# A change to a kernel

A Trainium2 kernel in raw Bass. Each change is traced through the code before it is run; then its result is given, and at the end why.

## The inputs

The reference program's inputs, by name, type and shape:

~~~text
L0_attn_x: float32 [8, 256, 256]
L0_attn_Wq: float32 [256, 2048]
L0_attn_bq: float32 [2048]
L0_attn_Wk: float32 [256, 512]
L0_attn_bk: float32 [512]
L0_attn_Wv: float32 [256, 512]
L0_attn_bv: float32 [512]
L0_attn_Wo: float32 [2048, 256]
L0_attn_bo: float32 [256]
L0_ffn_router_w: float32 [64, 256]
L0_ffn_w1: float32 [64, 96, 256]
L0_ffn_v1: float32 [64, 96, 256]
L0_ffn_w2: float32 [64, 96, 256]
~~~

## The kernel

This version passes the check below. Parts that the changes do not touch are left out, as marked.

~~~python
import concourse.bass as bass
from concourse import mybir
from contextlib import ExitStack, contextmanager
import numpy as np
B, S, D = 8, 256, 256
P = 128
T = B * S
TILES = T // P
KD = D // P
H, DH, KV = 16, 128, 4
G = H // KV
E, TOPK, F, C = 64, 8, 96, 32
EG = 4
GROUPS = E // EG
ROW = D + E
BLOCKS = 4
BT = T // BLOCKS
EPS = 1e-5
SCALE = 1.0 / float(np.sqrt(DH))
LOWEST = -3.0e38
WORK_PER_BLOCK = KV * (G + 1) + KD + KV * 4 + 4
SPLITS = KD + 2 + 2
class Tally:
    def __init__(self, sem):
        self.sem, self.fixed, self.turn = sem, 0, None
    def add(self, n=1):
        self.fixed += n
        return self.now()
    def now(self, back=0):
        value = self.fixed - back
        return value if self.turn is None else self.turn + value
@contextmanager
def turns(engine, count, rates):
    with engine.Fori(0, count) as i:
        before = [t.fixed for t, _ in rates]
        for t, per in rates:
            t.turn = i * per
        yield i
        for (t, per), was in zip(rates, before):
            assert t.fixed - was == per, (t.fixed - was, per)
    for t, per in rates:
        t.fixed += per * (count - 1)
        t.turn = None
def macaron_kernel(nc, x_in, wq_in, bq_in, wk_in, bk_in, wv_in, bv_in, wo_in, bo_in, router_in, up_in, down_in, out):
    f32, f32r, i32, u32 = mybir.dt.float32, mybir.dt.float32r, mybir.dt.int32, mybir.dt.uint32
    ALU, ACT, AX = mybir.AluOpType, mybir.ActivationFunctionType, mybir.AxisListType
    ds = bass.ds
    table = nc.dram_tensor("token_table", (T + 1, ROW), f32).ap()
    ctx = ExitStack()
    with ctx:
        def sem(name):
            return ctx.enter_context(nc.semaphore(name))
        def sb(stack, name, shape, dt=f32):
            return stack.enter_context(nc.sbuf_tensor(name, shape, dt))
        x = sb(ctx, "x", [P, TILES, D])
        ident = sb(ctx, "ident", [P, P])
# ... lines 57 to 62 left out
        bv = sb(ctx, "bv", [P, KV])
# ... lines 64 to 71 left out
        wq = [sb(ctx, f"wq_{n}", [P, KD, H * DH], f32r) for n in ("hi", "lo")]
        wk = [sb(ctx, f"wk_{n}", [P, KD, KV * DH], f32r) for n in ("hi", "lo")]
        wv = [sb(ctx, f"wv_{n}", [P, KD, KV * DH], f32r) for n in ("hi", "lo")]
        wo = [sb(ctx, f"wo_{n}", [P, H, D], f32r) for n in ("hi", "lo")]
# ... lines 76 to 109 left out
        with ExitStack() as attention:
            xn4 = sb(attention, "xn4", [P, 4, D])
            xT = [sb(attention, f"xT_{n}", [P, KD, BT], f32r) for n in ("hi", "lo")]
            q = [sb(attention, f"q_{n}", [P, 2, G, BT], f32r) for n in ("hi", "lo")]
            k = [sb(attention, f"k_{n}", [P, 2, BT], f32r) for n in ("hi", "lo")]
            v = [sb(attention, f"v_{n}", [P, 4, KV * DH], f32r) for n in ("hi", "lo")]
            probs = sb(attention, "probs", [P, 2, 4, S])
            probsT = [sb(attention, f"probsT_{n}", [P, 2, 2, S], f32r) for n in ("hi", "lo")]
            o = [sb(attention, f"o_{n}", [P, G, 2, S], f32r) for n in ("hi", "lo")]
            yT = sb(attention, "yT", [P, KD, BT])
            negmax = sb(attention, "negmax", [P, 2, 4])
            rowsum = sb(attention, "rowsum", [P, 2, 4])
            rowinv = sb(attention, "rowinv", [P, 2, 4])
        bank = [ctx.enter_context(nc.psum_tensor(f"bank{n}", [P, 512], f32)) for n in range(8)]
        scores_ps, probsT_ps, work_ps, out_ps = bank[0:2], bank[2:4], bank[4:6], bank[6:8]
# ... lines 125 to 173 left out
        xn4_ready = sem("xn4_ready")
        work_ready = sem("work_ready")
        work_high = sem("work_high")
        work_taken = sem("work_taken")
        scores_ready = sem("scores_ready")
        negmax_ready = sem("negmax_ready")
        exp_ready = sem("exp_ready")
        probs_ready = sem("probs_ready")
        probsT_raw = sem("probsT_raw")
        probsT_high = sem("probsT_high")
        probsT_taken = sem("probsT_taken")
        y_raw = sem("y_raw")
        yT_ready = sem("yT_ready")
        y_ready = sem("y_ready")
        y_taken = sem("y_taken")
        attention_done = sem("attention_done")
        def fills(n, last):
            kv, r = divmod(n, 4)
            if last and kv == KV - 1:
                return []
            more = [] if last or n != 11 else [("xT", 0), ("xT", 1)]
            return [[("k", 0), ("q", 0)], [("q", 1), ("q", 2)], [("q", 3)], more][r]
        block = ctx.enter_context(nc.Block())
        @block.sync
        def _(sp):
            for n in range(4):
                sp.dma_start(x[:, 4 * n:4 * n + 4, :],
                             x_in[512 * n:512 * n + 512, :].rearrange("(a p) d -> p a d", p=P)).then_inc(x_loaded[n], 16)
            for dst, src in ((router_w, router_in), (bq, bq_in), (bk, bk_in), (bv, bv_in), (bo, bo_in)):
                sp.dma_start(dst[:], src).then_inc(small_loaded, 16)
            xn_seen, weights_seen = Tally(xn_ready), Tally(weights_ready)
            ups_seen, downs_seen = Tally(up_done), Tally(down_done)
            def load_up(g, slot):
                sp.dma_start(up_w[:, slot, :, :, :], up_in[ds(g * P, P), :].rearrange(
                    "p (j k f) -> p j k f", j=EG, k=KD)).then_inc(up_loaded[slot], 16)
            def load_down(g, slot):
                sp.dma_start(down_w[:, slot, :, :], down_in[ds(g * F, F), :].rearrange(
                    "f (j d) -> f j d", j=EG)).then_inc(down_loaded[slot], 16)
            def expert_layer():
                for g in range(4):
                    load_up(g, g)
                for g in range(2):
                    load_down(g, g)
                rows = table[0:T, :].rearrange("(h p b) e -> h p b e", h=2, p=P)
                for n in range(4):
                    sp.wait_ge(xn_ready, xn_seen.add(4))
                    for half in range(2):
                        sp.dma_start(rows[half, :, 2 * n:2 * n + 2, 0:D],
                                     xn[:, 4 * n + half:4 * n + half + 3:2, :]).then_inc(table_written, 16)
                sp.wait_ge(weights_ready, weights_seen.add())
                for half in range(2):
                    sp.dma_start(rows[half, :, :, D:ROW],
                                 expw[:, half:TILES:2, :]).then_inc(table_written, 16)
                with turns(sp, 3, [(ups_seen, 4), (downs_seen, 4)]) as i:
                    for u in range(4):
                        sp.wait_ge(up_done, ups_seen.add())
                        load_up(i * 4 + u + 4, u)
                        sp.wait_ge(down_done, downs_seen.add())
                        load_down(i * 4 + u + 2, u % 2)
                ups_seen.add(4)
                for u in range(2):
                    sp.wait_ge(down_done, downs_seen.add())
                    load_down(14 + u, u)
                downs_seen.add(2)
            expert_layer()
            sp.wait_ge(attention_done, 1)
            expert_layer()
            final_seen = Tally(x_final)
            final_seen.add(TILES)
            with turns(sp, TILES // 2, [(final_seen, 2)]) as i:
                for u in range(2):
                    sp.wait_ge(x_final, final_seen.add())
                    sp.dma_start(out[ds(i * 2 * P + u * P, P), :],
                                 x[:, ds(i * 2 + u, 1), :].rearrange("p a d -> p (a d)")).then_inc(out_stored, 16)
            sp.wait_ge(out_stored, 16 * TILES)
# ... lines 249 to 263 left out
            def expert_layer():
                for half in range(2):
                    nc.gpsimd.iota(key_i32[64 * half:64 * half + 64, :], pattern=[[-1, 4], [-1024, 2], [-8, P]],
                                    base=T - 4 * half, channel_multiplier=0).then_inc(key_raw, 1)
                    pool.wait_ge(key_raw, raw.add())
                nc.gpsimd.tensor_copy(key_of_column[:], key_i32[:]).then_inc(key_ready, 1)
                pool.wait_ge(top8_ready, tops.add())
                nc.gpsimd.tensor_tensor(expw[:], logits[:], top8[:, :, 0:1].to_broadcast([P, TILES, E]),
                                        ALU.subtract).then_inc(shifted, 1)
                pool.wait_ge(chosen_ready, masks.add())
                pool.wait_ge(exps, exp_seen.add())
                nc.gpsimd.tensor_tensor(
                    expw[:].rearrange("p (h i) e -> p h i e", h=2), expw[:].rearrange("p (h i) e -> p h i e", h=2),
                    chosen[:].rearrange("p i h e -> p h i e"), ALU.mult).then_inc(masked, 1)
                pool.wait_ge(winv_ready, inv.add())
                nc.gpsimd.tensor_tensor(expw[:], expw[:], wsum[:, 1, :].unsqueeze(2).to_broadcast([P, TILES, E]),
                                        ALU.mult).then_inc(weights_ready, 1)
                pool.wait_ge(slot_ready, slot_seen.add(2))
                pool.wait_ge(table_written, written.add(160))
                pool.wait_ge(zero_stored, 16)
                for g in range(GROUPS):
                    if g >= 4:
                        pool.wait_ge(gathered[g % 4], arrived[g % 4].now())
                    nc.gpsimd.indirect_dma_start(
                        out=slots[:, g, :], out_offset=None, in_=table[:, :],
                        in_offset=bass.IndirectOffsetOnAxis(ap=slot_index[:, g:g + 1], axis=0),
                    ).then_inc(gathered[g % 4], 16)
                    arrived[g % 4].add(16)
# ... lines 292 to 322 left out
        def _(act):
# ... lines 324 to 329 left out
            def slot_step(s, parity, nxt, cur, prev):
# ... lines 331 to 337 left out
                if cur:
                    act.wait_ge(up_done, up_seen.add())
                    nc.scalar.activation(gate[:, parity, :], bank[2 + parity][:, 0:F], ACT.Silu).then_inc(gate_ready, 1)
                if prev:
                    act.wait_ge(weight_ready, weight_seen.add())
                    act.wait_ge(down_done, down_seen.add())
                    nc.scalar.activation(y_parts[:, ds(s - 1, 1), 0, :].rearrange("p a d -> p (a d)"), bank[7 - parity][:, 0:D],
                                         ACT.Identity, scale=slot_weight[:, ds(s - 1, 1)]).then_inc(y_high, 1)
            def expert_layer():
                deviations()
                with turns(nc.scalar, 4, [(xnT_seen, 2), (logits_seen, 1)]) as i:
                    for pair in range(2):
                        act.wait_ge(xnT_raw, xnT_seen.add())
                        nc.scalar.copy(xnT[:, pair].rearrange("p t k c -> p (t k c)"), bank[pair][:]).then_inc(xnT_ready, 1)
                    act.wait_ge(logits_raw, logits_seen.add())
                    nc.scalar.copy(logits[:, ds(i * 4, 4), :].rearrange("p t e -> p (t e)"),
                                   bank[2][:, 0:4 * E]).then_inc(logits_ready, 1)
                act.wait_ge(shifted, shift_seen.add())
                nc.scalar.activation(expw[:], expw[:], ACT.Exp).then_inc(exps, 1)
                act.wait_ge(slotsT_raw, sT_seen.add())
                nc.scalar.copy(slotsT[:, 0, :, :].rearrange("p k t -> p (k t)"), bank[0][:, 0:KD * P]).then_inc(slotsT_ready, 1)
                slot_step(0, 0, True, True, False)
                with turns(nc.scalar, 3, [(hT_seen, 4), (sT_seen, 4), (up_seen, 4), (weight_seen, 4), (down_seen, 4)]) as i:
                    for u in range(4):
                        slot_step(i * 4 + 1 + u, (1 + u) % 2, True, True, True)
                for s in range(13, GROUPS + 1):
                    slot_step(s, s % 2, s < GROUPS - 1, s < GROUPS, True)
# ... lines 365 to 367 left out
            uses = [0]
            def take_high(dst, bias=None):
                act.wait_ge(work_ready, work_seen.add())
                src = work_ps[uses[0] % 2]
                uses[0] += 1
                src = src[:] if dst.ndim == 2 else src[:].rearrange("p (h s) -> p h s", h=2)
                if bias is None:
                    nc.scalar.copy(dst, src).then_inc(work_high, 1)
                else:
                    nc.scalar.activation(dst, src, ACT.Identity, bias=bias).then_inc(work_high, 1)
            def take_fill(what, n, kv):
                if what == "k":
                    take_high(k[0][:, kv % 2, :], bk[:, kv:kv + 1])
                elif what == "q":
                    take_high(q[0][:, kv % 2, n, :], bq[:, G * kv + n:G * kv + n + 1])
                else:
                    take_high(xT[0][:, n, :])
            def exps_of(n, head):
                act.wait_ge(scores_ready, scores_seen.add())
                act.wait_ge(negmax_ready, max_seen.add())
                for qt in range(2):
                    t = 2 * head + qt
                    nc.scalar.activation(probs[:, n % 2, t, :], scores_ps[head][:, qt * S:qt * S + S], ACT.Exp,
                                         bias=negmax[:, n % 2, t:t + 1],
                                         accum_out=rowsum[:, n % 2, t:t + 1]).then_inc(exp_ready, 1)
            def steps(last):
                for n in range(16):
                    kv, r = divmod(n, 4)
                    bb, hp = divmod(r, 2)
                    for head in range(2):
                        act.wait_ge(probsT_raw, pT_seen.add())
                        nc.scalar.copy(probsT[0][:, head].rearrange("p c s -> p (c s)"),
                                       probsT_ps[head][:]).then_inc(probsT_high, 1)
                    more = list(fills(n, last))
                    for head in range(2):
                        if not (last and n == 15):
                            exps_of(n + 1, head)
                        if more:
                            take_fill(*more.pop(0), (kv + 1) % KV)
                    take_high(o[0][:, 2 * hp:2 * hp + 2, bb, :], bv[:, kv:kv + 1])
                if not last:
                    for t in range(4):
                        take_high(v[0][:, t, :])
                act.wait_ge(y_raw, y_seen.add())
                for d in range(KD):
                    nc.scalar.activation(yT[:, d, :], out_ps[d][:], ACT.Identity, bias=bo[:, d:d + 1]).then_inc(yT_ready, 1)
            act.wait_ge(small_loaded, 80)
            act.wait_ge(bq_scaled, 1)
            deviations()
            for n in range(KD):
                take_fill("xT", n, 0)
            for t in range(4):
                take_high(v[0][:, t, :])
            for what, n in [("k", 0)] + [("q", g) for g in range(G)]:
                take_fill(what, n, 0)
            for head in range(2):
                exps_of(0, head)
            with turns(nc.scalar, BLOCKS - 1, [(work_seen, WORK_PER_BLOCK), (pT_seen, 32), (scores_seen, 32),
                                               (max_seen, 32), (y_seen, 1)]):
                steps(False)
            steps(True)
            expert_layer()
        @block.vector
        def _(dve):
            linked = Tally(link)
            def tie(ins):
                ins.then_inc(link, 1)
                dve.wait_ge(link, linked.add())
            nc.vector.sem_inc(down_free, 2)
            tie(nc.vector.memset(quadrant[:], 0.0))
# ... lines 438 to 445 left out
            def layer_norm_stats(first):
                for a in range(TILES):
                    if first and a % 4 == 0:
                        dve.wait_ge(x_loaded[a // 4], 16)
                    last = nc.vector.bn_stats(stats[:, a, :], x[:, a, :])
                tie(last)
# ... lines 452 to 458 left out
                tie(nc.vector.scalar_tensor_tensor(var, var, 1.0 / D, gap2, ALU.mult, ALU.add))
                nc.vector.tensor_scalar(var, var, EPS, None, ALU.add).then_inc(var_ready, 1)
                dve.wait_ge(root_ready, roots_seen.add())
                tie(nc.vector.reciprocal(rstd, gap2))
                tie(nc.vector.tensor_tensor(gap2, rstd, rstd, ALU.mult))
# ... lines 464 to 466 left out
            def slot_step(s, parity, u, cur, prev):
                if cur:
                    dve.wait_ge(gathered[u], arrived[u].add(16))
                    tie(nc.vector.tensor_tensor(weight4[:, parity, :], slots[:, ds(s, 1), ds(s + D, EG, step=GROUPS)].rearrange(
                        "p a e -> p (a e)"), quadrant[:], ALU.mult))
                    nc.vector.tensor_reduce(slot_weight[:, ds(s, 1)], weight4[:, parity, :], AX.X, ALU.add).then_inc(weight_ready, 1)
                    dve.wait_ge(gate_ready, gates_seen.add())
                    nc.vector.tensor_tensor(hidden[:, parity, :], gate[:, parity, :], bank[2 + parity][:, F:2 * F],
                                            ALU.mult).then_inc(hidden_ready, 1)
# ... lines 476 to 482 left out
            def expert_layer(first):
# ... lines 484 to 536 left out
                def add(a, u):
                    dve.wait_ge(combined, combined_seen.add())
                    xa = x[:, ds(a, 1), :].rearrange("p a d -> p (a d)")
                    tie(nc.vector.tensor_tensor(xa, xa, bank[u][:, 0:D], ALU.add))
                    nc.vector.tensor_tensor(xa, xa, bank[u][:, D:2 * D], ALU.add).then_inc(x_final, 1)
                mark(0)
                with turns(nc.vector, TILES // 2 - 1, [(linked, 3), (combined_seen, 2)]) as i:
# ... lines 544 to 550 left out
                add(TILES - 1, 1)
                dve.wait_ge(x_final, TILES if first else 2 * TILES)
            def first_keys(n):
                return slot_keys[:, 8 * n:8 * n + 8]
            expert_layer(True)
            dve.wait_ge(small_loaded, 80)
            nc.vector.tensor_scalar(bq[:], bq[:], SCALE, None, ALU.mult).then_inc(bq_scaled, 1)
            dve.wait_ge(bq_scaled, 1)
            high_work, pT_high = Tally(work_high), Tally(probsT_high)
            scores_seen, exp_seen, y_seen = Tally(scores_ready), Tally(exp_ready), Tally(y_ready)
            uses = [0]
            def normalise_tokens(i):
                for t in range(4):
                    a = i * 4 + t if isinstance(i, int) else i * 4 + (t + 4)
                    last = nc.vector.tensor_scalar(xn4[:, t, :], x[:, ds(a, 1), :].rearrange("p a d -> p (a d)"),
                                                   mean[:, ds(a, 1)], rstd[:, ds(a, 1)], ALU.subtract, ALU.mult)
                last.then_inc(xn4_ready, 1)
            def take_low(hi, lo, bias=None):
                dve.wait_ge(work_high, high_work.add())
                src = work_ps[uses[0] % 2]
                uses[0] += 1
                src = src[:] if hi.ndim == 2 else src[:].rearrange("p (h s) -> p h s", h=2)
                if bias is None:
                    nc.vector.tensor_tensor(lo, src, hi.bitcast(f32), ALU.subtract).then_inc(work_taken, 1)
                else:
                    nc.vector.scalar_tensor_tensor(lo, src, bias, hi.bitcast(f32), ALU.add, ALU.subtract).then_inc(work_taken, 1)
            def take_fill(what, n, kv):
                if what == "k":
                    take_low(*[t[:, kv % 2, :] for t in k], bk[:, kv:kv + 1])
                elif what == "q":
                    take_low(*[t[:, kv % 2, n, :] for t in q], bq[:, G * kv + n:G * kv + n + 1])
                else:
                    take_low(*[t[:, n, :] for t in xT])
            def maxima(n):
                for head in range(2):
                    dve.wait_ge(scores_ready, scores_seen.add())
                    nc.vector.reduce_max(negmax[:, n % 2, 2 * head:2 * head + 2],
                                         scores_ps[head][:].rearrange("p (t s) -> p t s", t=2), AX.X,
                                         negate=True).then_inc(negmax_ready, 1)
            def normalise_probs(n):
                dve.wait_ge(exp_ready, exp_seen.add(4))
                tie(nc.vector.reciprocal(rowinv[:, n % 2, :], rowsum[:, n % 2, :]))
                for t in range(4):
                    last = nc.vector.tensor_scalar(probs[:, n % 2, t, :], probs[:, n % 2, t, :],
                                                   rowinv[:, n % 2, t:t + 1], None, ALU.mult)
                last.then_inc(probs_ready, 1)
            def steps(i, last):
                for n in range(16):
                    kv, r = divmod(n, 4)
                    bb, hp = divmod(r, 2)
                    for head in range(2):
                        dve.wait_ge(probsT_high, pT_high.add())
                        nc.vector.tensor_tensor(probsT[1][:, head].rearrange("p c s -> p (c s)"), probsT_ps[head][:],
                                                probsT[0][:, head].rearrange("p c s -> p (c s)").bitcast(f32),
                                                ALU.subtract).then_inc(probsT_taken, 1)
                    if not (last and n == 15):
                        maxima(n + 1)
                    for what, m in fills(n, last):
                        take_fill(what, m, (kv + 1) % KV)
                    if n == 9 and not last:
                        normalise_tokens(i)
                    if not (last and n == 15):
                        normalise_probs(n + 1)
                    take_low(*[t[:, 2 * hp:2 * hp + 2, bb, :] for t in o], bv[:, kv:kv + 1])
                if not last:
                    for t in range(4):
                        take_low(*[w[:, t, :] for w in v])
                for pair in range(2):
                    dve.wait_ge(y_ready, y_seen.add())
                    xa = x[:, ds(i * 4 + 2 * pair, 2), :].rearrange("p t d -> p (t d)")
                    last_add = nc.vector.tensor_tensor(xa, xa, probsT_ps[pair][:], ALU.add)
                    last_add.then_inc(y_taken, 1)
            layer_norm_stats(False)
            dve.wait_ge(weights_split, SPLITS)
            normalise_tokens(0)
            for n in range(KD):
                take_fill("xT", n, 0)
            for t in range(4):
                take_low(*[w[:, t, :] for w in v])
            for what, n in [("k", 0)] + [("q", g) for g in range(G)]:
                take_fill(what, n, 0)
            maxima(0)
            normalise_probs(0)
            with turns(nc.vector, BLOCKS - 1, [(linked, 16), (high_work, WORK_PER_BLOCK), (pT_high, 32),
                                               (scores_seen, 32), (exp_seen, 64), (y_seen, 2)]) as i:
                steps(i, False)
            steps(BLOCKS - 1, True)
            dve.wait_ge(y_taken, 2 * BLOCKS)
            nc.vector.sem_inc(attention_done, 1)
            expert_layer(False)
        @block.tensor
        def _(pe):
# ... lines 643 to 655 left out
            def slot_step(s, parity, nxt, cur, prev):
                if prev:
                    pe.wait_ge(hidden_ready, hidden_seen.add())
                    nc.tensor.transpose(bank[5 - parity][0:F, 0:P], hidden[:, 1 - parity, :], ident[:]).then_inc(hiddenT_raw, 1)
                if nxt:
                    transpose_slots(s + 1, 1 - parity, (s + 1) % 4)
# ... lines 662 to 677 left out
            def expert_layer(first):
                for n in range(4):
# ... lines 680 to 687 left out
                    for pair in range(2):
                        pe.wait_ge(xnT_ready, xnT_seen.add())
                        if pair == 0 and logits_taken.now() > 0:
                            pe.wait_ge(logits_ready, logits_taken.now())
                        for t in range(2):
                            for kd in range(KD):
# ... lines 694 to 709 left out
                for s in range(GROUPS + 1):
                    slot_step(s, s % 2, s < GROUPS - 1, s < GROUPS, s > 0)
                pe.wait_ge(down_free, free_seen.now() + 2)
                with turns(nc.tensor, TILES // 2, [(hot_seen, 2)]) as i:
                    for u in range(2):
# ... lines 715 to 719 left out
            pe.wait_ge(constants, 2)
            pe.wait_ge(small_loaded, 80)
            expert_layer(True)
            taken, xn4_seen, pT_taken = Tally(work_taken), Tally(xn4_ready), Tally(probsT_taken)
            probs_seen, yT_seen, y_out = Tally(probs_ready), Tally(yT_ready), Tally(y_taken)
            uses = [0]
            issued = Tally(work_taken)
            def work():
                if not (issued.turn is None and issued.fixed < 2):
                    pe.wait_ge(work_taken, issued.now(back=1))
                issued.add()
                uses[0] += 1
                return work_ps[(uses[0] - 1) % 2]
            def three(dst, w, m, start, stop):
                mm(dst, w[0], m[0], start=start, stop=False)
                mm(dst, w[0], m[1], start=False, stop=False)
                return mm(dst, w[1], m[0], start=False, stop=stop)
            def project(what, n, kv):
                ps = work()
                if what == "xT":
                    for t in range(4):
                        last = nc.tensor.transpose(ps[:, t * P:t * P + P], xn4[:, t, n * P:n * P + P], ident[:])
                else:
                    w, c = (wk, kv * DH) if what == "k" else (wq, (G * kv + n) * DH)
                    for kd in range(KD):
                        last = three(ps[:], [a[:, kd, c:c + DH] for a in w], [a[:, kd, :] for a in xT], kd == 0, kd == KD - 1)
                last.then_inc(work_ready, 1)
            def project_v():
                for t in range(4):
                    ps = work()
                    for kd in range(KD):
                        last = three(ps[:], [a[:, kd, t * P:t * P + P] for a in xT], [a[:, kd, :] for a in wv], kd == 0, kd == KD - 1)
                    last.then_inc(work_ready, 1)
            def scores(n):
                kv, r = divmod(n % 16, 4)
                bb, hp = divmod(r, 2)
                for head in range(2):
                    for qt in range(2):
                        c = bb * S + qt * P
                        last = three(scores_ps[head][:, qt * S:qt * S + S], [a[:, kv % 2, 2 * hp + head, c:c + P] for a in q],
                                     [a[:, kv % 2, bb * S:bb * S + S] for a in k], True, True)
                    last.then_inc(scores_ready, 1)
            def steps(i, last_block):
                for n in range(16):
                    kv, r = divmod(n, 4)
                    bb, hp = divmod(r, 2)
                    if n == 0:
                        pe.wait_ge(y_taken, y_out.now())
                    pe.wait_ge(probs_ready, probs_seen.add())
                    for head in range(2):
                        for qt in range(2):
                            for c in range(2):
                                last = nc.tensor.transpose(probsT_ps[head][:, c * S + qt * P:c * S + qt * P + P],
                                                           probs[:, n % 2, 2 * head + qt, c * P:c * P + P], ident[:])
                        last.then_inc(probsT_raw, 1)
                    if not (last_block and n == 15):
                        if r == 3:
                            pe.wait_ge(work_taken, issued.now(back=1))
                        scores(n + 1)
                    if n == 11 and not last_block:
                        pe.wait_ge(xn4_ready, xn4_seen.add())
                    for what, m in fills(n, last_block):
                        if n == 12 and what == "k":
                            pe.wait_ge(work_taken, issued.now(back=1))
                        project(what, m, (kv + 1) % KV)
                    if r == 0 and kv > 0:
                        project_out(kv - 1, len(fills(n, last_block)))
                    pe.wait_ge(probsT_taken, pT_taken.add(2))
                    if n == 0:
                        pe.wait_ge(work_taken, issued.now(back=2))
                    ps = work()
                    for c in range(2):
                        last = three(ps[:].rearrange("p (h s) -> p h s", h=2), [a[:, 2 * bb + c, kv * DH:kv * DH + DH] for a in v],
                                     [a[:, :, c, :] for a in probsT], c == 0, c == 1)
                    last.then_inc(work_ready, 1)
                if not last_block:
                    project_v()
                project_out(KV - 1, 0 if last_block else 4)
                yT_seen.add(KD)
                pe.wait_ge(yT_ready, yT_seen.now())
                for pair in range(2):
                    for t in range(2):
                        for d in range(KD):
                            c = (2 * pair + t) * P
                            last = nc.tensor.transpose(probsT_ps[pair][:, t * D + d * P:t * D + d * P + P],
                                                       yT[:, d, c:c + P], ident[:])
                    last.then_inc(y_ready, 1)
                y_out.add(2)
            def project_out(kv, since):
                pe.wait_ge(work_taken, issued.now(back=since))
                for d in range(KD):
                    for g in range(G):
                        last = three(out_ps[d][:], [a[:, G * kv + g, d * P:d * P + P] for a in wo],
                                     [a[:, g, :, :].rearrange("p b s -> p (b s)") for a in o],
                                     kv == 0 and g == 0, kv == KV - 1 and g == G - 1)
                if kv == KV - 1:
                    last.then_inc(y_raw, 1)
            pe.wait_ge(weights_split, SPLITS)
            pe.wait_ge(xn4_ready, xn4_seen.add())
            for n in range(KD):
                project("xT", n, 0)
            pe.wait_ge(work_taken, issued.now())
            project_v()
            for what, n in [("k", 0)] + [("q", g) for g in range(G)]:
                project(what, n, 0)
            pe.wait_ge(work_taken, issued.now())
            scores(0)
            with turns(nc.tensor, BLOCKS - 1, [(issued, WORK_PER_BLOCK), (xn4_seen, 1), (pT_taken, 32), (probs_seen, 16),
                                               (yT_seen, KD), (y_out, 2)]) as i:
                steps(i, False)
            steps(BLOCKS - 1, True)
            expert_layer(False)
def kernel(L0_attn_x, L0_attn_Wq, L0_attn_bq, L0_attn_Wk, L0_attn_bk, L0_attn_Wv, L0_attn_bv, L0_attn_Wo, L0_attn_bo,
           L0_ffn_router_w, L0_ffn_w1, L0_ffn_v1, L0_ffn_w2):
# ... lines 834 to 850 left out
    args = [nc.dram_tensor(n, a.shape, mybir.dt.from_np(a.dtype), kind="ExternalInput").ap() for n, a in arrays.items()]
    result = nc.dram_tensor("out", (T, D), mybir.dt.float32, kind="ExternalOutput").ap()
# ... lines 853 to 856 left out
~~~

## The check

Each version is built for the chip and then run in the instruction-level simulator with its race detector on. The run must end, and the outputs must be finite and agree with the reference within bounds. A version can fail by a data race, a semaphore race, a deadlock, NaN or inf, wrong values, a read of memory that it has not written, or a refusal by the build. The simulator fills memory that was never written with NaN and refuses most reads of bytes that still belong to an earlier tile.

## Change 1, to the kernel above

~~~diff
--- before.py
+++ after.py
@@ -18,7 +18,8 @@
 EPS = 1e-5
 SCALE = 1.0 / float(np.sqrt(DH))
 LOWEST = -3.0e38
-WORK_PER_BLOCK = KV * (G + 1) + KD + KV * 4 + 4
+STEPS = 16
+WORK_PER_BLOCK = KV * (G + 1) + KD + STEPS + 4 + 2
 SPLITS = KD + 2 + 2
 class Tally:
     def __init__(self, sem):
@@ -115,7 +116,7 @@
             v = [sb(attention, f"v_{n}", [P, 4, KV * DH], f32r) for n in ("hi", "lo")]
             probs = sb(attention, "probs", [P, 2, 4, S])
             probsT = [sb(attention, f"probsT_{n}", [P, 2, 2, S], f32r) for n in ("hi", "lo")]
-            o = [sb(attention, f"o_{n}", [P, G, 2, S], f32r) for n in ("hi", "lo")]
+            o = [sb(attention, f"o_{n}", [P, 2, 2, S], f32r) for n in ("hi", "lo")]
             yT = sb(attention, "yT", [P, KD, BT])
             negmax = sb(attention, "negmax", [P, 2, 4])
             rowsum = sb(attention, "rowsum", [P, 2, 4])
@@ -185,14 +186,22 @@
         y_raw = sem("y_raw")
         yT_ready = sem("yT_ready")
         y_ready = sem("y_ready")
-        y_taken = sem("y_taken")
         attention_done = sem("attention_done")
+        def place(n):
+            return n // 4 % KV, n % 4 // 2, n % 2
+        first_fills = ([("xT", h, 0) for h in range(KD)] + [("v", t, 0) for t in range(4)] + [("k", 0, 0)]
+                       + [("q", g, 0) for g in range(G)])
         def fills(n, last):
-            kv, r = divmod(n, 4)
-            if last and kv == KV - 1:
+            if last and n >= 12:
                 return []
-            more = [] if last or n != 11 else [("xT", 0), ("xT", 1)]
-            return [[("k", 0), ("q", 0)], [("q", 1), ("q", 2)], [("q", 3)], more][r]
+            kv = (n // 4 + 1) % KV
+            r = n % 4
+            more = [("k", 0, kv), ("q", 0, kv)] if r == 0 else [("q", r, kv)]
+            if n == 11 and not last:
+                more += [("xT", h, 0) for h in range(KD)]
+            if 12 <= n < 16:
+                more += [("v", r, 0)]
+            return more
         block = ctx.enter_context(nc.Block())
         @block.sync
         def _(sp):
@@ -381,7 +390,7 @@
                 elif what == "q":
                     take_high(q[0][:, kv % 2, n, :], bq[:, G * kv + n:G * kv + n + 1])
                 else:
-                    take_high(xT[0][:, n, :])
+                    take_high((xT if what == "xT" else v)[0][:, n, :])
             def exps_of(n, head):
                 act.wait_ge(scores_ready, scores_seen.add())
                 act.wait_ge(negmax_ready, max_seen.add())
@@ -390,42 +399,41 @@
                     nc.scalar.activation(probs[:, n % 2, t, :], scores_ps[head][:, qt * S:qt * S + S], ACT.Exp,
                                          bias=negmax[:, n % 2, t:t + 1],
                                          accum_out=rowsum[:, n % 2, t:t + 1]).then_inc(exp_ready, 1)
-            def steps(last):
-                for n in range(16):
-                    kv, r = divmod(n, 4)
-                    bb, hp = divmod(r, 2)
-                    for head in range(2):
-                        act.wait_ge(probsT_raw, pT_seen.add())
-                        nc.scalar.copy(probsT[0][:, head].rearrange("p c s -> p (c s)"),
-                                       probsT_ps[head][:]).then_inc(probsT_high, 1)
-                    more = list(fills(n, last))
-                    for head in range(2):
-                        if not (last and n == 15):
-                            exps_of(n + 1, head)
-                        if more:
-                            take_fill(*more.pop(0), (kv + 1) % KV)
-                    take_high(o[0][:, 2 * hp:2 * hp + 2, bb, :], bv[:, kv:kv + 1])
-                if not last:
-                    for t in range(4):
-                        take_high(v[0][:, t, :])
+            def output():
                 act.wait_ge(y_raw, y_seen.add())
                 for d in range(KD):
                     nc.scalar.activation(yT[:, d, :], out_ps[d][:], ACT.Identity, bias=bo[:, d:d + 1]).then_inc(yT_ready, 1)
+            def step(n, last=False):
+                kv, bb, hp = place(n)
+                if not (last and n == 15):
+                    for head in range(2):
+                        exps_of(n + 1, head)
+                for head in range(2):
+                    act.wait_ge(probsT_raw, pT_seen.add())
+                    nc.scalar.copy(probsT[0][:, head].rearrange("p c s -> p (c s)"),
+                                   probsT_ps[head][:]).then_inc(probsT_high, 1)
+                if n == STEPS:
+                    output()
+                for job in fills(n, last):
+                    take_fill(*job)
+                take_high(o[0][:, n % 2, :, :], bv[:, kv:kv + 1])
+                if n == STEPS:
+                    uses[0] += 2
             act.wait_ge(small_loaded, 80)
             act.wait_ge(bq_scaled, 1)
             deviations()
-            for n in range(KD):
-                take_fill("xT", n, 0)
-            for t in range(4):
-                take_high(v[0][:, t, :])
-            for what, n in [("k", 0)] + [("q", g) for g in range(G)]:
-                take_fill(what, n, 0)
+            for job in first_fills:
+                take_fill(*job)
             for head in range(2):
                 exps_of(0, head)
-            with turns(nc.scalar, BLOCKS - 1, [(work_seen, WORK_PER_BLOCK), (pT_seen, 32), (scores_seen, 32),
+            step(0)
+            with turns(nc.scalar, BLOCKS - 1, [(work_seen, WORK_PER_BLOCK - 2), (pT_seen, 32), (scores_seen, 32),
                                                (max_seen, 32), (y_seen, 1)]):
-                steps(False)
-            steps(True)
+                for n in range(1, STEPS + 1):
+                    step(n)
+            for n in range(1, STEPS):
+                step(n, last=True)
+            output()
             expert_layer()
         @block.vector
         def _(dve):
@@ -580,7 +588,7 @@
                 elif what == "q":
                     take_low(*[t[:, kv % 2, n, :] for t in q], bq[:, G * kv + n:G * kv + n + 1])
                 else:
-                    take_low(*[t[:, n, :] for t in xT])
+                    take_low(*[t[:, n, :] for t in (xT if what == "xT" else v)])
             def maxima(n):
                 for head in range(2):
                     dve.wait_ge(scores_ready, scores_seen.add())
@@ -594,48 +602,46 @@
                     last = nc.vector.tensor_scalar(probs[:, n % 2, t, :], probs[:, n % 2, t, :],
                                                    rowinv[:, n % 2, t:t + 1], None, ALU.mult)
                 last.then_inc(probs_ready, 1)
-            def steps(i, last):
-                for n in range(16):
-                    kv, r = divmod(n, 4)
-                    bb, hp = divmod(r, 2)
-                    for head in range(2):
-                        dve.wait_ge(probsT_high, pT_high.add())
-                        nc.vector.tensor_tensor(probsT[1][:, head].rearrange("p c s -> p (c s)"), probsT_ps[head][:],
-                                                probsT[0][:, head].rearrange("p c s -> p (c s)").bitcast(f32),
-                                                ALU.subtract).then_inc(probsT_taken, 1)
-                    if not (last and n == 15):
-                        maxima(n + 1)
-                    for what, m in fills(n, last):
-                        take_fill(what, m, (kv + 1) % KV)
-                    if n == 9 and not last:
-                        normalise_tokens(i)
-                    if not (last and n == 15):
-                        normalise_probs(n + 1)
-                    take_low(*[t[:, 2 * hp:2 * hp + 2, bb, :] for t in o], bv[:, kv:kv + 1])
-                if not last:
-                    for t in range(4):
-                        take_low(*[w[:, t, :] for w in v])
+            def output(i):
                 for pair in range(2):
                     dve.wait_ge(y_ready, y_seen.add())
                     xa = x[:, ds(i * 4 + 2 * pair, 2), :].rearrange("p t d -> p (t d)")
-                    last_add = nc.vector.tensor_tensor(xa, xa, probsT_ps[pair][:], ALU.add)
-                    last_add.then_inc(y_taken, 1)
+                    nc.vector.tensor_tensor(xa, xa, work_ps[uses[0] % 2][:], ALU.add).then_inc(work_taken, 1)
+                    uses[0] += 1
+            def step(n, i=None, last=False):
+                kv, bb, hp = place(n)
+                if not (last and n == 15):
+                    maxima(n + 1)
+                for head in range(2):
+                    dve.wait_ge(probsT_high, pT_high.add())
+                    nc.vector.tensor_tensor(probsT[1][:, head].rearrange("p c s -> p (c s)"), probsT_ps[head][:],
+                                            probsT[0][:, head].rearrange("p c s -> p (c s)").bitcast(f32),
+                                            ALU.subtract).then_inc(probsT_taken, 1)
+                if not (last and n == 15):
+                    normalise_probs(n + 1)
+                for job in fills(n, last):
+                    take_fill(*job)
+                if n == 9 and not last:
+                    normalise_tokens(i)
+                take_low(*[t[:, n % 2, :, :] for t in o], bv[:, kv:kv + 1])
+                if n == STEPS:
+                    output(i)
             layer_norm_stats(False)
             dve.wait_ge(weights_split, SPLITS)
             normalise_tokens(0)
-            for n in range(KD):
-                take_fill("xT", n, 0)
-            for t in range(4):
-                take_low(*[w[:, t, :] for w in v])
-            for what, n in [("k", 0)] + [("q", g) for g in range(G)]:
-                take_fill(what, n, 0)
+            for job in first_fills:
+                take_fill(*job)
             maxima(0)
             normalise_probs(0)
-            with turns(nc.vector, BLOCKS - 1, [(linked, 16), (high_work, WORK_PER_BLOCK), (pT_high, 32),
+            step(0)
+            with turns(nc.vector, BLOCKS - 1, [(linked, 16), (high_work, WORK_PER_BLOCK - 2), (pT_high, 32),
                                                (scores_seen, 32), (exp_seen, 64), (y_seen, 2)]) as i:
-                steps(i, False)
-            steps(BLOCKS - 1, True)
-            dve.wait_ge(y_taken, 2 * BLOCKS)
+                for n in range(1, STEPS + 1):
+                    step(n, i)
+            for n in range(1, STEPS):
+                step(n, last=True)
+            output(BLOCKS - 1)
+            dve.wait_ge(work_taken, len(first_fills) + 3 + BLOCKS * WORK_PER_BLOCK - 3 - 4 - KD - G - 1)
             nc.vector.sem_inc(attention_done, 1)
             expert_layer(False)
         @block.tensor
@@ -720,114 +726,123 @@
             pe.wait_ge(constants, 2)
             pe.wait_ge(small_loaded, 80)
             expert_layer(True)
-            taken, xn4_seen, pT_taken = Tally(work_taken), Tally(xn4_ready), Tally(probsT_taken)
-            probs_seen, yT_seen, y_out = Tally(probs_ready), Tally(yT_ready), Tally(y_taken)
-            uses = [0]
+            xn4_seen, pT_taken, probs_seen, yT_seen = Tally(xn4_ready), Tally(probsT_taken), Tally(probs_ready), Tally(yT_ready)
+            exp_seen, scored, uses = Tally(exp_ready), [False], [0]
             issued = Tally(work_taken)
+            last_use = {}
             def work():
                 if not (issued.turn is None and issued.fixed < 2):
                     pe.wait_ge(work_taken, issued.now(back=1))
                 issued.add()
                 uses[0] += 1
                 return work_ps[(uses[0] - 1) % 2]
-            def three(dst, w, m, start, stop):
-                mm(dst, w[0], m[0], start=start, stop=False)
-                mm(dst, w[0], m[1], start=False, stop=False)
-                return mm(dst, w[1], m[0], start=False, stop=stop)
+            def three(dst, w, m, start, stop, shared=False):
+                mm(dst, w[0], m[0], start=start, stop=False, skip_group_check=shared)
+                mm(dst, w[0], m[1], start=False, stop=False, skip_group_check=shared)
+                return mm(dst, w[1], m[0], start=False, stop=stop, skip_group_check=shared)
+            def on_chip(what):
+                pe.wait_ge(work_taken, issued.now(back=uses[0] - last_use[what]))
             def project(what, n, kv):
                 ps = work()
                 if what == "xT":
                     for t in range(4):
                         last = nc.tensor.transpose(ps[:, t * P:t * P + P], xn4[:, t, n * P:n * P + P], ident[:])
+                elif what == "v":
+                    for kd in range(KD):
+                        last = three(ps[:], [a[:, kd, n * P:n * P + P] for a in xT], [a[:, kd, :] for a in wv], kd == 0, kd == KD - 1)
                 else:
                     w, c = (wk, kv * DH) if what == "k" else (wq, (G * kv + n) * DH)
                     for kd in range(KD):
                         last = three(ps[:], [a[:, kd, c:c + DH] for a in w], [a[:, kd, :] for a in xT], kd == 0, kd == KD - 1)
                 last.then_inc(work_ready, 1)
-            def project_v():
-                for t in range(4):
-                    ps = work()
-                    for kd in range(KD):
-                        last = three(ps[:], [a[:, kd, t * P:t * P + P] for a in xT], [a[:, kd, :] for a in wv], kd == 0, kd == KD - 1)
-                    last.then_inc(work_ready, 1)
+                last_use[(what, n) if what == "q" else what] = uses[0]
             def scores(n):
-                kv, r = divmod(n % 16, 4)
-                bb, hp = divmod(r, 2)
+                kv, bb, hp = place(n)
+                if n % 4 == 0:
+                    on_chip("k")
+                if n % 4 < 2:
+                    on_chip(("q", 2 * hp + 1))
                 for head in range(2):
+                    if scored[0]:
+                        pe.wait_ge(exp_ready, exp_seen.add(2))
                     for qt in range(2):
                         c = bb * S + qt * P
                         last = three(scores_ps[head][:, qt * S:qt * S + S], [a[:, kv % 2, 2 * hp + head, c:c + P] for a in q],
                                      [a[:, kv % 2, bb * S:bb * S + S] for a in k], True, True)
                     last.then_inc(scores_ready, 1)
-            def steps(i, last_block):
-                for n in range(16):
-                    kv, r = divmod(n, 4)
-                    bb, hp = divmod(r, 2)
-                    if n == 0:
-                        pe.wait_ge(y_taken, y_out.now())
-                    pe.wait_ge(probs_ready, probs_seen.add())
+                scored[0] = True
+            def transpose_probs(n):
+                pe.wait_ge(probs_ready, probs_seen.add())
+                for head in range(2):
+                    for qt in range(2):
+                        for c in range(2):
+                            last = nc.tensor.transpose(probsT_ps[head][:, c * S + qt * P:c * S + qt * P + P],
+                                                       probs[:, n % 2, 2 * head + qt, c * P:c * P + P], ident[:])
+                    last.then_inc(probsT_raw, 1)
+            def output_product(n):
+                kv, bb, hp = place(n)
+                on_chip("o")
+                for d in range(KD):
                     for head in range(2):
-                        for qt in range(2):
-                            for c in range(2):
-                                last = nc.tensor.transpose(probsT_ps[head][:, c * S + qt * P:c * S + qt * P + P],
-                                                           probs[:, n % 2, 2 * head + qt, c * P:c * P + P], ident[:])
-                        last.then_inc(probsT_raw, 1)
-                    if not (last_block and n == 15):
-                        if r == 3:
-                            pe.wait_ge(work_taken, issued.now(back=1))
-                        scores(n + 1)
-                    if n == 11 and not last_block:
-                        pe.wait_ge(xn4_ready, xn4_seen.add())
-                    for what, m in fills(n, last_block):
-                        if n == 12 and what == "k":
-                            pe.wait_ge(work_taken, issued.now(back=1))
-                        project(what, m, (kv + 1) % KV)
-                    if r == 0 and kv > 0:
-                        project_out(kv - 1, len(fills(n, last_block)))
-                    pe.wait_ge(probsT_taken, pT_taken.add(2))
-                    if n == 0:
-                        pe.wait_ge(work_taken, issued.now(back=2))
+                        last = three(out_ps[d][:, bb * S:bb * S + S], [a[:, G * kv + 2 * hp + head, d * P:d * P + P] for a in wo],
+                                     [a[:, n % 2, head, :] for a in o], n % STEPS == 0 and head == 0, n % STEPS == STEPS - 1 and head == 1,
+                                     shared=True)
+                if n % STEPS == STEPS - 1:
+                    last.then_inc(y_raw, 1)
+            def output():
+                pe.wait_ge(yT_ready, yT_seen.add(KD))
+                for pair in range(2):
                     ps = work()
-                    for c in range(2):
-                        last = three(ps[:].rearrange("p (h s) -> p h s", h=2), [a[:, 2 * bb + c, kv * DH:kv * DH + DH] for a in v],
-                                     [a[:, :, c, :] for a in probsT], c == 0, c == 1)
-                    last.then_inc(work_ready, 1)
-                if not last_block:
-                    project_v()
-                project_out(KV - 1, 0 if last_block else 4)
-                yT_seen.add(KD)
-                pe.wait_ge(yT_ready, yT_seen.now())
-                for pair in range(2):
                     for t in range(2):
                         for d in range(KD):
                             c = (2 * pair + t) * P
-                            last = nc.tensor.transpose(probsT_ps[pair][:, t * D + d * P:t * D + d * P + P],
-                                                       yT[:, d, c:c + P], ident[:])
+                            last = nc.tensor.transpose(ps[:, t * D + d * P:t * D + d * P + P], yT[:, d, c:c + P], ident[:])
                     last.then_inc(y_ready, 1)
-                y_out.add(2)
-            def project_out(kv, since):
-                pe.wait_ge(work_taken, issued.now(back=since))
-                for d in range(KD):
-                    for g in range(G):
-                        last = three(out_ps[d][:], [a[:, G * kv + g, d * P:d * P + P] for a in wo],
-                                     [a[:, g, :, :].rearrange("p b s -> p (b s)") for a in o],
-                                     kv == 0 and g == 0, kv == KV - 1 and g == G - 1)
-                if kv == KV - 1:
-                    last.then_inc(y_raw, 1)
+            def step(n, last=False):
+                kv, bb, hp = place(n)
+                if not (last and n == 15):
+                    scores(n + 1)
+                transpose_probs(n)
+                if n == STEPS:
+                    output_product(n - 1)
+                jobs = fills(n, last)
+                for m, job in enumerate(jobs):
+                    if n == 11 and job[0] == "xT" and job[1] == 0:
+                        pe.wait_ge(xn4_ready, xn4_seen.add())
+                    if n == 12 and m == 0:
+                        on_chip("xT")
+                    project(*job)
+                    if m == 0 and 0 < n < STEPS:
+                        output_product(n - 1)
+                if not jobs:
+                    output_product(n - 1)
+                pe.wait_ge(probsT_taken, pT_taken.add(2))
+                if n % STEPS == 0:
+                    on_chip("v")
+                ps = work()
+                for c in range(2):
+                    product = three(ps[:].rearrange("p (h s) -> p h s", h=2), [a[:, 2 * bb + c, kv * DH:kv * DH + DH] for a in v],
+                                    [a[:, :, c, :] for a in probsT], c == 0, c == 1)
+                product.then_inc(work_ready, 1)
+                last_use["o"] = uses[0]
+                if n == STEPS:
+                    output()
             pe.wait_ge(weights_split, SPLITS)
             pe.wait_ge(xn4_ready, xn4_seen.add())
-            for n in range(KD):
-                project("xT", n, 0)
-            pe.wait_ge(work_taken, issued.now())
-            project_v()
-            for what, n in [("k", 0)] + [("q", g) for g in range(G)]:
-                project(what, n, 0)
-            pe.wait_ge(work_taken, issued.now())
+            for n, job in enumerate(first_fills):
+                if n == KD:
+                    on_chip("xT")
+                project(*job)
             scores(0)
+            step(0)
             with turns(nc.tensor, BLOCKS - 1, [(issued, WORK_PER_BLOCK), (xn4_seen, 1), (pT_taken, 32), (probs_seen, 16),
-                                               (yT_seen, KD), (y_out, 2)]) as i:
-                steps(i, False)
-            steps(BLOCKS - 1, True)
+                                               (exp_seen, 64), (yT_seen, KD)]):
+                for n in range(1, STEPS + 1):
+                    step(n)
+            for n in range(1, STEPS):
+                step(n, last=True)
+            output_product(STEPS - 1)
+            output()
             expert_layer(False)
 def kernel(L0_attn_x, L0_attn_Wq, L0_attn_bq, L0_attn_Wk, L0_attn_bk, L0_attn_Wv, L0_attn_bv, L0_attn_Wo, L0_attn_bo,
            L0_ffn_router_w, L0_ffn_w1, L0_ffn_v1, L0_ffn_w2):
~~~

### Trace

1. Hunks in order.
- `STEPS = 16`; `WORK_PER_BLOCK` becomes 20+2+16+4+2 = 44 (it was 42).
- `o` shrinks from G to 2 rows, so SBUF use falls.
- `y_taken` goes; `place`, `first_fills` and a new `fills` arrive, with v jobs at n = 12 to 15.
- ACT: `take_fill` handles v; `step` covers n = 0, then 1..16 in the loop, then 1..15; `output` writes `yT`.
- DVE: the same order; `output` adds from `work_ps` and increments `work_taken`; a new final wait.
- PE: `on_chip` and `last_use`; `scores` waits on `exp_ready`; `output_product` accumulates in half banks; `output` uses `work_ps`.

2. Do the `turns` counts hold? Fills for n = 1..16: n = 4, 8, 12, 16 give k and q0 (8); the other twelve give one q (12); n = 11 adds 2 xT; n = 12..15 add 4 v. That is 26, plus 16 o uses and 2 outputs = 44, the PE figure. ACT and DVE `high_work` have 42 = `WORK_PER_BLOCK - 2`. `exp_seen` on PE gets 4 per step, 64. `linked` gets one tie per `normalise_probs`, 16. `probs_seen` is 16 and `pT_taken` 32. All asserts hold.

3. Do the `work_ps` parities agree? The first fills are 11 uses and step 0 adds k, q0, o, giving 14. A trip adds 44, which is even, so each bank choice repeats. ACT adds 2 to `uses[0]` after step 16, and DVE counts its two adds. They agree.

4. Is the final DVE wait reachable? 11+3+176-3-4-2-4-1 = 176. Increments: 11 + 3 + 3·44 = 146, and the last block gives 13 fills (n = 1..11), 15 o and 2 outputs = 30. The total is 176, so the wait is exact.

5. Can `scores(n + 1)` before `transpose_probs(n)` deadlock? At step 0, PE waits `exp_ready` 2, then 4. These come from `exps_of(0, head)`, which needs `scores(0)` and `maxima(0)`, all earlier. `scores(1)` needs q3, whose take comes from `first_fills`. Then ACT runs `exps_of(1)` before the `probsT` copies, and PE has already issued `scores(1)`. At step 16, `output_product(15)` comes before the fills, and ACT takes `output()` before its fills. No cycle appears. The `exp_ready` wait also protects `scores_ps`: the exps themselves wait for `negmax_ready`, so the maximum has been read.

6. Half-bank accumulation in `out_ps`: n = 0, head 0 starts at columns 0:256 and clears the whole bank's bits. n = 2 writes columns 256:512 with `start` false. The Trainium skill (PSUM) says a matmul without first_mm overwrites where the bit is clear, and later ones add. Columns are disjoint, so the sums are right. The next block's start comes in step 1, after PE has waited `yT_ready` in `output()`, so ACT has read the banks.

7. In the loop, `on_chip("o")` at n = 1 is traced once, with step 0 as its predecessor: back = 1 after q1. On later trips two y uses also lie between; now(back=1) then waits for those as well, which is stronger, and PE has already issued them. `o[:, n % 2]` at step n+2 is written after PE issued `output_product(n)` in step n+1, with `work_ready` coming after it. Closed.

8. The `xT` buffer: at n = 11 the order is q3, xT0, xT1. ACT writes `xT[0]` after a `work_ready` that follows q3's matmuls, and MATMULs complete in program order. At n = 12 `on_chip("xT")` waits before k. Closed.

9. The `v` buffer: is it free when v is refilled? It remains `[P, 4, KV * DH]`, one copy, no parity. The old code ran `project_v()` after all sixteen steps. Now `if 12 <= n < 16: more += [("v", r, 0)]`. In the first trip, n = 12: jobs are k, q0 and ("v", 0, 0). PE issues `project("v", 0, 0)` and increments `work_ready`. ACT then does `take_high(v[0][:, 0, :])`, writing all 512 columns of tile 0, and DVE writes `v[1]` tile 0.
Later in the same PE step, `place(12)` = (3, 0, 0), so the product reads `a[:, 2 * bb + c, kv * DH:kv * DH + DH]`: tiles 0 and 1, columns 384:512. These must be the current block's values.

10. Does a wait order those accesses? Before the product PE waits `probsT_taken`, then `on_chip("v")` only if `n % STEPS == 0`, false at 12. `work()` waits `issued.now(back=1)`: everything before v0, not v0 itself. ACT's write waits only for `work_ready` of v0, which precedes the PE reads. The `probsT_taken` increments come from DVE before it reaches its fills, so they prove nothing about v0. The ACT write and the PE read of `v[0]` tile 0 are unordered; `v[1]` with DVE likewise. This is a data race in every trip.

11. What about the values? At n = 13, `place(13)` = (3, 0, 1) reads tiles 0 and 1 again, and by its `work()` v0 is surely taken, so tile 0 already holds the next block's tokens. v1 is now in flight. At n = 14 tile 2 is in flight while tiles 2 and 3 are read; at n = 15 tile 2 is replaced and tile 3 is in flight. Even a lucky order at 12 leaves blocks 0 to 2 wrong for kv = 3. The last block has no v fills after n = 11 and is spared.

12. Remaining places. `x` rows: `normalise_tokens(i)` at n = 9 reads tiles 4i+4.., while `output(i)` writes tiles 4i.. later on the same engine. `k[kv % 2]` at n = 12 takes parity 0, last read by `scores(11)` in step 10. `probs[(n+1) % 2]` is rewritten after `scores(n + 1)`, which PE issued after `transpose_probs(n - 1)`. Each closes.

13. Weighing: the counts, banks and waits around the rotated loop hold, and nothing printed stops the build or the run. The refill of single-buffered `v` during steps 12 to 15 conflicts with the products still reading it. No semaphore orders the two, so the race detector should meet it at n = 12 of the first trip. Wrong values would follow from the same lines, but only later in the comparison. Forecast: a data race.

Verdict before the run: it fails with a data race (chance of passing: 3 in 100).

### Result

The version failed with a data race.

~~~text
RaceCondition: Single-core race (core 0)
WRITE(v_hi) without proper synchronization with prior op READ(v_hi) which is PE instruction #1240, but this WRITE is only synchronized with PE instructions through #1238.
Prior Instruction I-4924 :  PE Matmult out=[dt.float32@bank5_set:[[512, 128], [1, 512]]] in=[dt.float32r@probsT_lo_set:[[1024, 128], [512, 2], [1, 256]], dt.float32r@v_hi_set+384:[[2048, 128], [1, 128]]] start_tensor_calc=False stop_tensor_calc=False tile_size=(128, 128) tile_position=(0, 0) 
Current Instruction I-1075 : ACT TensorCopy wait:S[work_ready]>=R[Activation_tmp_1072] out=[dt.float32r@v_hi_set:[[2048, 128], [1, 512]]] in=[dt.float32@bank4_set:[[512, 128], [1, 512]]]  update:S[work_high]++1
~~~

## Trying a fix

Step 10 found it: the ACT copy into `v_hi` races with PE read #1240 at offset 384 and is ordered only through #1238. A tile's refill must follow its last product: step 13 for tiles 0 and 1, step 15 for 2 and 3.

~~~diff
--- before.py
+++ after.py
@@ -200,6 +200,8 @@
             if n == 11 and not last:
                 more += [("xT", h, 0) for h in range(KD)]
-            if 12 <= n < 16:
-                more += [("v", r, 0)]
+            if n in (14, 15):
+                more += [("v", n - 14, 0)]
+            if n == STEPS:
+                more += [("v", t, 0) for t in (2, 3)]
             return more
         block = ctx.enter_context(nc.Block())
~~~

Each v fill's `work_ready` now follows the last product that reads its tile; `on_chip("v")` at step 16 waits for all four before the next block reads them. A trip keeps 44 uses, the last block none of these fills, and `xT` stays until n = 27. The longer distance from k to `scores(4)` on later trips only strengthens that wait. The remaining risk is a fault hidden behind the race, such as the half-bank groups. Chance of passing: 88 in 100.

The patched version passed the check.

The run confirms that the race is gone and shows no second fault; the patched version was not run on a chip. The patch cures the fault by moving the refills themselves. It gives up the v fill in steps 12 and 13 and puts two fills in step 16, where `on_chip("v")` also waits for tiles 2 and 3, though `place(16)` reads only tiles 0 and 1.

## Why change 1 failed

The rule follows from the code: the write that refills a single-buffered tile must be ordered after PE's last read of it, and the next first read must be ordered after that write. Before the change `project_v()` stood after all sixteen steps, so program order on PE put each refill behind the products, and step 0 then waited on `work_taken`.

A chip would be harmed by the failing version: the Trainium skill (architecture) calls unsynchronised access by two engines a real hazard, and by n = 13 tile 0 is already replaced by order of the semaphores (not run).

The trace in hindsight. The forecast of a data race was right. Steps 9 and 10 decided it, and they hold: `work()` with back=1 leaves v0 out of the wait before the product. The recounts of 44 uses per trip and 176 for the final wait agree with the code. Step 11's wrong values follow from the code, but the run stopped at the race. The patched version's pass in the simulator agrees with the closings of steps 5 to 8, whose lines it keeps.

To carry over. When the refill of a single-buffered operand moves earlier into a pipelined loop, list for each tile the last step that reads it, and check that the refilling write is ordered after that read, as here by waiting for a producer issued behind it, and that the next first read is ordered after that tile's refill.
